# A change to a kernel

A Trainium2 kernel in Tile for eight cores. Each change is traced through the code before it is run; then its result is given, and at the end why.

## The inputs

From the reference program:

~~~python
kernel_name = 'mk_flamingo_gated_d1_seqx_r4_0554d2'
~~~

The reference program's inputs, by name, type and shape, before any split over the cores:

~~~text
x: bfloat16 [8, 256, 256]
ctx_768: bfloat16 [8, 120, 192]
g_xattn: bfloat16 [1]
g_ffn: bfloat16 [1]
L0_xattn_Wq: bfloat16 [256, 512]
L0_xattn_Wk: bfloat16 [192, 512]
L0_xattn_Wv: bfloat16 [192, 512]
L0_xattn_Wout: bfloat16 [512, 256]
L0_xattn_bout: bfloat16 [256]
L0_ffn_gate_w: bfloat16 [256, 8]
L0_ffn_w_gate: bfloat16 [8, 256, 512]
L0_ffn_w_up: bfloat16 [8, 256, 512]
L0_ffn_w_down: bfloat16 [8, 512, 256]
L0_ffn_ws_gate: bfloat16 [256, 512]
L0_ffn_ws_up: bfloat16 [256, 512]
L0_ffn_ws_down: bfloat16 [512, 256]
~~~

## The kernel

This version passes the check below.

~~~python
import concourse.bass as bass
from concourse import mybir
from concourse.libnrt import PhysicalAddress, get_dma_mask_from_physical, logical_to_physical_core_id
from concourse.masks import make_identity
F32 = mybir.dt.float32
BF16 = mybir.dt.bfloat16
ACT = mybir.ActivationFunctionType
ALU = mybir.AluOpType
AX = mybir.AxisListType
HEADS = 8
NCTX = 120
LN_EPS = 1e-5
TOPK_EPS = 1e-20
CAP = 128
def input_shard_spec():
    cores = ("core_a", "core_b", "hbm")
    return {"x": (cores, None, None), "ctx_768": (cores, None, None)}
def kernel(tc, ins, outs):
    nc = tc.nc
    out = outs[0]
    x = ins["x"]
    ctx = ins["ctx_768"]
    from contextlib import ExitStack
    with ExitStack() as es:
        cp = es.enter_context(tc.sbuf_pool(name="const", bufs=1))
        wp = es.enter_context(tc.sbuf_pool(name="work", bufs=1))
        hp = es.enter_context(tc.sbuf_pool(name="hid", bufs=6))
        pp = es.enter_context(tc.psum_pool(name="ps", bufs=6))
        rp = es.enter_context(tc.sbuf_pool(name="rest", bufs=1))
        yp = es.enter_context(tc.psum_pool(name="yps", bufs=1))
        def bank(dt=F32):
            n = 512 if dt == F32 else 1024
            return pp.tile([128, n], dt, name="bank", tag="bank")
        xs = cp.tile([128, 2, 256], BF16, name="xs")
        nc.sync.dma_start(out=xs[:], in_=x[0].rearrange("(p t) h -> p t h", t=2))
        cs = cp.tile([NCTX, 192], BF16, name="cs")
        nc.scalar.dma_start(out=cs[:], in_=ctx[0])
        wk = cp.tile([96, 2, 512], BF16, name="wk")
        nc.sync.dma_start(out=wk[:], in_=ins["L0_xattn_Wk"].rearrange("(p c) n -> p c n", c=2))
        wq = cp.tile([128, 2, 512], BF16, name="wq")
        nc.scalar.dma_start(out=wq[:], in_=ins["L0_xattn_Wq"].rearrange("(p c) n -> p c n", c=2))
        nc.scalar.preload_act_table_set("natural_log_exp_and_others")
        wo = cp.tile([128, 4, 256], BF16, name="wo")
        nc.sync.dma_start(out=wo[:], in_=ins["L0_xattn_Wout"].rearrange("(k p) n -> p k n", p=128))
        gx = cp.tile([128, 2], BF16, name="gx")
        nc.sync.dma_start(out=gx[:, 0:1], in_=ins["g_xattn"][:].partition_broadcast(128))
        nc.sync.dma_start(out=gx[:, 1:2], in_=ins["g_ffn"][:].partition_broadcast(128))
        wv = cp.tile([96, 2, 512], BF16, name="wv")
        nc.sync.dma_start(out=wv[:], in_=ins["L0_xattn_Wv"].rearrange("(p c) n -> p c n", c=2))
        gw = cp.tile([128, 2, 8], BF16, name="gw")
        nc.sync.dma_start(out=gw[:], in_=ins["L0_ffn_gate_w"].rearrange("(p c) e -> p c e", c=2))
        WG, WU, WD = [None] * 9, [None] * 9, [None] * 9
        def shared_in(dst, src, c, n, name):
            dst[0] = cp.tile([128, c, n], BF16, name=name)
            return dst[0], ins[src].rearrange("(p c) n -> p c n", c=c)
        def experts_in(dst, src, c, n, lo, hi):
            tile = cp.tile([128, hi - lo, c, n], BF16, name=f"{src}{lo}")
            for e in range(lo, hi):
                dst[e + 1] = tile[:, e - lo]
            nc.sync.dma_start(out=tile[:], in_=ins[src][lo:hi].rearrange("e (p c) n -> p e c n", c=c))
        for dst, src in ((WG, "L0_ffn_ws_gate"), (WU, "L0_ffn_ws_up")):
            t_, i_ = shared_in(dst, src, 2, 512, src)
            nc.sync.dma_start(out=t_[:], in_=i_)
        bo = cp.tile([1, 256], BF16, name="bo")
        nc.sync.dma_start(out=bo[:], in_=ins["L0_xattn_bout"][:].unsqueeze(0))
        boT = cp.tile([128, 2], BF16, name="boT")
        nc.sync.dma_start(out=boT[:], in_=ins["L0_xattn_bout"].rearrange("(p c) -> p c", c=2))
        experts_in(WG, "L0_ffn_w_gate", 2, 512, 0, 4)
        experts_in(WU, "L0_ffn_w_up", 2, 512, 0, 4)
        experts_in(WD, "L0_ffn_w_down", 4, 256, 0, 4)
        for lo in (4, 6):
            experts_in(WG, "L0_ffn_w_gate", 2, 512, lo, lo + 2)
            experts_in(WU, "L0_ffn_w_up", 2, 512, lo, lo + 2)
        td, di = shared_in(WD, "L0_ffn_ws_down", 4, 256, "wd0")
        nc.sync.dma_start(out=td[:, 0:2], in_=di[:, 0:2])
        experts_in(WD, "L0_ffn_w_down", 4, 256, 4, 6)
        experts_in(WD, "L0_ffn_w_down", 4, 256, 6, 8)
        nc.sync.dma_start(out=td[:, 2:4], in_=di[:, 2:4])
        order = es.enter_context(ExitStack())
        order.enter_context(
            tc.manual_schedule(
                engines={mybir.EngineType.PE, mybir.EngineType.Activation, mybir.EngineType.DVE, mybir.EngineType.Pool}
            )
        )
        ident = cp.tile([128, 128], BF16, name="ident")
        make_identity(nc, ident[:])
        ones = cp.tile([128, 128], BF16, name="ones")
        nc.vector.memset(ones[:], 1.0)
        eps = cp.tile([128, 1], F32, name="eps")
        nc.vector.memset(eps[:], LN_EPS)
        kbd = cp.tile([128, 4, 2, NCTX], BF16, name="kbd")
        nc.vector.memset(kbd[:], 0.0)
        vx = cp.tile([NCTX, 8, 65], BF16, name="vx")
        nc.vector.memset(vx[:, :, 64:65], 1.0)
        upper = cp.tile([128, 128], BF16, name="upper")
        nc.gpsimd.memset(upper[:], 1.0)
        nc.gpsimd.affine_select(
            out=upper[:], in_=upper[:], compare_op=ALU.is_gt, fill=0.0, base=0, pattern=[[1, 128]], channel_multiplier=-1
        )
        ioti = cp.tile([128, 256], mybir.dt.int32, name="ioti")
        nc.gpsimd.iota(ioti[:], pattern=[[1, 256]], base=1, channel_multiplier=0)
        iot = cp.tile([128, 256], BF16, name="iot")
        nc.gpsimd.tensor_copy(iot[:], ioti[:])
        every = cp.tile([128, 7, 2, 256], BF16, name="every")
        nc.gpsimd.memset(every[:], 0.0)
        ioth = cp.tile([128, 512], mybir.dt.float16, name="ioth")
        nc.gpsimd.iota(ioth[:], pattern=[[1, 512]], base=1, channel_multiplier=0, allow_small_or_imprecise_dtypes=True)
        yoP = cp.tile([128, 2, 640], BF16, name="yoP")
        nc.gpsimd.memset(yoP[:], 0.0)
        ones8 = cp.tile([128, 8], F32, name="ones8")
        nc.gpsimd.memset(ones8[:], 1.0)
        offx = wp.tile([128, 9], F32, name="offx")
        nc.gpsimd.memset(offx[:], 0.0)
        spare = yp.tile([128, 512], F32, name="spare", tag="yb0")
        def warm(n):
            for _ in range(n):
                nc.tensor.matmul(spare[:, 0:128], ones[:], ones[:], start=True, stop=True, skip_group_check=True)
        warm(19)
        st1 = wp.tile([128, 2, 6], F32, name="st1")
        mv1 = wp.tile([128, 2, 2], F32, name="mv1")
        rs1 = wp.tile([128, 2], F32, name="rs1")
        xn = wp.tile([128, 2, 256], BF16, name="xn")
        for t in range(2):
            nc.vector.bn_stats(out=st1[:, t, :], in_=xs[:, t, :])
            nc.vector.bn_aggr(out=mv1[:, t, :], in_=st1[:, t, :])
            nc.scalar.activation(rs1[:, t : t + 1], mv1[:, t, 1:2], ACT.Ln, bias=eps[:])
            nc.scalar.activation(rs1[:, t : t + 1], rs1[:, t : t + 1], ACT.Exp, scale=-0.5)
        pxr = bank(BF16)[:, 0:512].rearrange("p (c n) -> p c n", c=2)
        for t in range(2):
            for c in range(2):
                nc.tensor.transpose(pxr[:, c, t * 128 : (t + 1) * 128], xs[:, t, c::2], ident[:])
        pc = bank(BF16)
        pcv = pc[:96, 0:240].rearrange("p (c n) -> p c n", c=2)
        for c in range(2):
            nc.tensor.transpose(pcv[:, c, :], cs[:, c::2], ident[:NCTX, :NCTX])
        cT = cp.tile([96, 2, NCTX], BF16, name="cT")
        nc.vector.tensor_copy(cT[:], pcv)
        def normalize(t):
            nc.vector.tensor_scalar(
                xn[:, t, :], xs[:, t, :], mv1[:, t, 0:1], rs1[:, t : t + 1], ALU.subtract, ALU.mult
            )
        normalize(0)
        xsT = wp.tile([128, 2, 256], BF16, name="xsT")
        nc.vector.tensor_copy(xsT[:, 0, :], pxr[:, 0, :])
        nc.scalar.copy(xsT[:, 1, :], pxr[:, 1, :])
        normalize(1)
        tgc = wp.tile([128, 2], F32, name="tgc")
        tg2 = cp.tile([128, 2], F32, name="tg2")
        tgb = cp.tile([128, 256], BF16, name="tgb")
        nc.gpsimd.memset(tgb[:], 0.0)
        tgbT = wp.tile([128, 2], BF16, name="tgbT")
        warm(3)
        pks = [bank(), bank()]
        def keys(m):
            pkv = pks[m // 2][:, 0:240].rearrange("p (m n) -> p m n", m=2)
            for c in range(2):
                nc.tensor.matmul(pkv[:, m % 2, :], wk[:, c, m * 128 : (m + 1) * 128], cT[:, c, :], start=(c == 0), stop=(c == 1))
        def kcopy_half(m2, a, eng):
            pkv = pks[m2][:, 0:240].rearrange("p (m n) -> p m n", m=2)
            eng(kbd[64 * a : 64 * a + 64, 2 * m2 : 2 * m2 + 2, a, :], pkv[64 * a : 64 * a + 64])
        xT = wp.tile([128, 2, 256], BF16, name="xT")
        def x_t(t):
            ps = bank(BF16)
            for c in range(2):
                nc.tensor.transpose(ps[:, c * 128 : (c + 1) * 128], xn[:, t, c::2], ident[:])
            nc.vector.tensor_copy(xT[:, :, t * 128 : (t + 1) * 128], ps[:, 0:256].rearrange("p (c n) -> p c n", c=2))
        keys(0)
        keys(1)
        kcopy_half(0, 0, nc.scalar.copy)
        kcopy_half(0, 1, nc.scalar.copy)
        x_t(0)
        keys(2)
        keys(3)
        nc.vector.tensor_scalar(tgc[:], gx[:], 30.0, -30.0, ALU.min, ALU.max)
        nc.scalar.activation(tgc[:], tgc[:], ACT.Exp, scale=2.0)
        x_t(1)
        kcopy_half(1, 0, nc.scalar.copy)
        kcopy_half(1, 1, nc.vector.tensor_copy)
        nc.vector.tensor_scalar(tgc[:], tgc[:], 1.0, None, ALU.add)
        nc.vector.reciprocal(tgc[:], tgc[:])
        nc.vector.tensor_scalar(tg2[:], tgc[:], -2.0, 1.0, ALU.mult, ALU.add)
        qT = wp.tile([128, 4, 256], BF16, name="qT")
        def queries(t):
            ps = bank()
            for k in range(4):
                for c in range(2):
                    nc.tensor.matmul(
                        ps[:, k * 128 : (k + 1) * 128], wq[:, c, k * 128 : (k + 1) * 128], xT[:, c, t * 128 : (t + 1) * 128],
                        start=(c == 0), stop=(c == 1),
                    )
            return ps
        def query_copy(t, ps):
            for g in range(2):
                nc.scalar.mul(
                    qT[:, 2 * g : 2 * g + 2, t * 128 : (t + 1) * 128],
                    ps[:, g * 256 : (g + 1) * 256].rearrange("p (m n) -> p m n", m=2), 0.125,
                )
        woT = wp.tile([128, 2, 512], BF16, name="woT")
        wot = yp.tile([128, 1024], BF16, name="wot", tag="yb1")[:].rearrange("p (c n) -> p c n", c=2)
        def wout_t(c):
            for k in range(4):
                nc.tensor.transpose(wot[:, c, k * 128 : (k + 1) * 128], wo[:, k, c::2], ident[:])
            nc.scalar.copy(woT[:, c, :], wot[:, c, :])
        pq0 = queries(0)
        query_copy(0, pq0)
        pq1 = queries(1)
        negm = wp.tile([128, 2, 8], BF16, name="negm")
        eT = wp.tile([NCTX, 2, 8, 128], BF16, name="eT")
        att = wp.tile([128, 2, 512], BF16, name="att")
        rsum = wp.tile([128, 2, 8], F32, name="rsum")
        aT = wp.tile([128, 2, 4, 128], BF16, name="aT")
        pst, pav, pat = {}, {}, {}
        def maxes(t, g):
            psim = bank()
            for pr in range(2):
                k = g * 2 + pr
                nc.tensor.matmul(
                    psim[:, pr * 240 : (pr + 1) * 240], qT[:, k, t * 128 : (t + 1) * 128],
                    kbd[:, k].rearrange("p a n -> p (a n)"), start=True, stop=True,
                )
            nc.vector.tensor_reduce(
                out=negm[:, t, g * 4 : g * 4 + 4], in_=psim[:, 0:480].rearrange("p (h n) -> p h n", h=4),
                axis=AX.X, op=ALU.max, negate=True,
            )
        def sims(t, g):
            pst[t, g] = bank()
            for j in range(4):
                k, a = g * 2 + j // 2, j % 2
                nc.tensor.matmul(
                    pst[t, g][:NCTX, j * 128 : (j + 1) * 128], kbd[:, k, a, :], qT[:, k, t * 128 : (t + 1) * 128],
                    start=(j == 0), stop=False, skip_group_check=True,
                )
        def exps(t, g):
            for j in range(4):
                h = g * 4 + j
                nc.tensor.matmul(
                    pst[t, g][:NCTX, j * 128 : (j + 1) * 128], negm[:, t, h : h + 1].to_broadcast([128, NCTX]), ident[:],
                    start=False, stop=(j == 3), skip_group_check=True,
                )
            nc.scalar.activation(
                eT[:, t, g * 4 : g * 4 + 4, :], pst[t, g][:NCTX, :].rearrange("p (h n) -> p h n", h=4), ACT.Exp
            )
        def av(t, g):
            pav[t, g] = bank()
            for j in range(4):
                h = g * 4 + j
                nc.tensor.matmul(pav[t, g][:, j * 65 : (j + 1) * 65], eT[:, t, h, :], vx[:, h, :], start=True, stop=True)
        def norm(t, g):
            v = pav[t, g][:, 0:260].rearrange("p (h d) -> p h d", h=4)
            r = rsum[:, t, g * 4 : g * 4 + 4]
            nc.vector.reciprocal(r, v[:, :, 64])
            nc.vector.tensor_tensor(
                att[:, t, g * 256 : (g + 1) * 256].rearrange("p (h d) -> p h d", h=4),
                v[:, :, 0:64], r.unsqueeze(2).to_broadcast([128, 4, 64]), ALU.mult,
            )
        def att_t(t, g):
            pat[t, g] = bank(BF16)
            for k in range(2):
                kk = 2 * g + k
                nc.tensor.transpose(pat[t, g][:, k * 128 : (k + 1) * 128], att[:, t, kk * 128 : (kk + 1) * 128], ident[:])
        def att_copy(t, g, eng):
            eng(aT[:, t, 2 * g : 2 * g + 2, :], pat[t, g][:, 0:256].rearrange("p (k n) -> p k n", k=2))
        def wout(t, g):
            for k in range(2 * g, 2 * g + 2):
                nc.tensor.matmul(
                    po[t][:, 0:256], aT[:, t, k, :], wo[:, k, :], start=False, stop=(k == 3), skip_group_check=True
                )
        gws = wp.tile([128, 2, 8], F32, name="gws")
        gwc = wp.tile([128, 2, 2, 8], BF16, name="gwc")
        wps = wp.tile([128, 4, 8], F32, name="wps")
        wpr = wp.tile([128, 4, 2, 8], BF16, name="wpr")
        def high_low(dst, src, eng):
            eng.tensor_copy(dst[:, :, 0, :], src)
            eng.tensor_tensor(dst[:, :, 1, :], src, dst[:, :, 0, :], ALU.subtract)
        def flat(v):
            return v.rearrange("p a e -> p (a e)")
        def centre():
            ps = bank()
            for c in range(2):
                nc.tensor.matmul(ps[:, 0:8], ones[:], gw[:, c, :], start=(c == 0), stop=(c == 1))
            nc.vector.scalar_tensor_tensor(
                gws[:], ps[:, 0:8].unsqueeze(1).to_broadcast([128, 2, 8]), -1.0 / 256.0, gw[:], ALU.mult, ALU.add
            )
            high_low(gwc, gws[:], nc.gpsimd)
        lg = {}
        def wprime():
            ps = bank()[:, 0:64].rearrange("p (k n) -> p k n", k=4)
            for k in range(4):
                for c in range(2):
                    nc.tensor.matmul(
                        ps[:, k, :], woT[:, c, k * 128 : (k + 1) * 128], flat(gwc[:, c]), start=(c == 0), stop=(c == 1)
                    )
            nc.vector.tensor_reduce(
                out=wps[:], in_=ps.rearrange("p k (a e) -> p k e a", a=2), axis=AX.X, op=ALU.add
            )
            high_low(wpr, wps[:], nc.vector)
        def logits_x():
            lg["ps"] = bank()[:, 0:32].rearrange("p (t n) -> p t n", t=2)
            for c in range(2):
                nc.tensor.matmul(
                    lg["ps"], tgbT[:, c : c + 1].to_broadcast([128, 128]),
                    flat(gwc[:, c]).unsqueeze(1).to_broadcast([128, 2, 16]), start=(c == 0), stop=False, skip_group_check=True,
                )
            for t in range(2):
                for c in range(2):
                    nc.tensor.matmul(
                        lg["ps"][:, t, :], xsT[:, c, t * 128 : (t + 1) * 128], flat(gwc[:, c]),
                        start=False, stop=False, skip_group_check=True,
                    )
        def logits_a(t, g):
            for k in range(2 * g, 2 * g + 2):
                nc.tensor.matmul(
                    lg["ps"][:, t, :], aT[:, t, k, :], flat(wpr[:, k]), start=False, stop=(k == 3), skip_group_check=True
                )
        def residual(dst, t, start):
            nc.tensor.matmul(dst, ident[:], xs[:, t, :], start=start, stop=False, skip_group_check=True)
            nc.tensor.matmul(dst, ones[:], tgb[:], start=False, stop=False, skip_group_check=True)
        maxes(0, 0)
        query_copy(1, pq1)
        maxes(0, 1)
        wout_t(0)
        pv = bank()
        for c in range(2):
            nc.tensor.matmul(pv[:NCTX, :], cT[:, c, :], wv[:, c, :], start=(c == 0), stop=(c == 1))
        nc.scalar.activation(
            vx[:, :, 0:64], pv[:NCTX, :].rearrange("p (h d) -> p h d", h=8), ACT.Copy, scale=tg2[:NCTX, 0:1]
        )
        nc.gpsimd.tensor_scalar(tgb[0:1, :], bo[:], tg2[0:1, 0:1], None, ALU.mult)
        nc.gpsimd.tensor_scalar(tgbT[:], boT[:], tg2[:, 0:1], None, ALU.mult)
        wus = cp.tile([128, 2, 512], BF16, name="wus")
        nc.gpsimd.tensor_scalar(wus[:], WU[0][:], tg2[:, 1:2], 1.0, ALU.mult, ALU.mult)
        maxes(1, 0)
        sims(0, 0)
        exps(0, 0)
        maxes(1, 1)
        sims(0, 1)
        exps(0, 1)
        sims(1, 0)
        exps(1, 0)
        sims(1, 1)
        av(0, 0)
        exps(1, 1)
        av(0, 1)
        norm(0, 0)
        wout_t(1)
        po = [yp.tile([128, 512], F32, name=f"po{t}", tag=f"yb{t}") for t in range(2)]
        centre()
        norm(0, 1)
        av(1, 0)
        att_t(0, 0)
        residual(po[0][:, 0:256], 0, True)
        att_copy(0, 0, nc.scalar.copy)
        norm(1, 0)
        att_t(0, 1)
        att_copy(0, 1, nc.scalar.copy)
        av(1, 1)
        norm(1, 1)
        wprime()
        wout(0, 0)
        att_t(1, 0)
        att_copy(1, 0, nc.scalar.copy)
        wout(0, 1)
        logits_x()
        residual(po[1][:, 0:256], 1, True)
        att_t(1, 1)
        att_copy(1, 1, nc.scalar.copy)
        logits_a(0, 0)
        logits_a(0, 1)
        wout(1, 0)
        logits_a(1, 0)
        logits_a(1, 1)
        wout(1, 1)
        x2 = wp.tile([128, 2, 256], BF16, name="x2")
        st2 = wp.tile([128, 2, 6], F32, name="st2")
        mv2 = wp.tile([128, 2, 2], F32, name="mv2")
        rs2 = wp.tile([128, 2], F32, name="rs2")
        hrs = wp.tile([128, 2], F32, name="hrs")
        nmr = wp.tile([128, 2], F32, name="nmr")
        x2T = wp.tile([128, 2, 256], BF16, name="x2T")
        def stats2(t):
            nc.vector.bn_stats(out=st2[:, t, :], in_=po[t][:, 0:256])
            nc.vector.bn_aggr(out=mv2[:, t, :], in_=st2[:, t, :])
        def rstd2(t):
            nc.scalar.activation(rs2[:, t : t + 1], mv2[:, t, 1:2], ACT.Ln, bias=eps[:])
            nc.scalar.activation(rs2[:, t : t + 1], rs2[:, t : t + 1], ACT.Exp, scale=-0.5)
        def transposed(src, t, dst, eng):
            ps = bank(BF16)
            for c in range(2):
                nc.tensor.transpose(ps[:, c * 128 : (c + 1) * 128], src[:, t, c::2], ident[:])
            eng(dst[:, :, t * 128 : (t + 1) * 128], ps[:, 0:256].rearrange("p (c n) -> p c n", c=2))
        y = bank()[:].rearrange("p (t n) -> p t n", t=2)
        def again(t, steps):
            terms = [(ident[:], xs[:, t, :]), (ones[:], tgb[:])] + [(aT[:, t, k, :], wo[:, k, :]) for k in range(4)]
            for i in steps:
                nc.tensor.matmul(
                    y[:, t, :], *terms[i], start=(t == 0 and i == 0), stop=False, skip_group_check=True
                )
        def negmean(t):
            nc.vector.scalar_tensor_tensor(nmr[:, t : t + 1], mv2[:, t, 0:1], -1.0, rs2[:, t : t + 1], ALU.mult, ALU.mult)
        def second_norm(t):
            nc.scalar.activation(
                x2[:, t, :], po[t][:, 0:256], ACT.Identity, bias=nmr[:, t : t + 1], scale=rs2[:, t : t + 1]
            )
        lgs = wp.tile([128, 2, 8], F32, name="lgs")
        mx = wp.tile([128, 2, 8], F32, name="mx")
        mr = wp.tile([128, 2, 8], F32, name="mr")
        mask = wp.tile([128, 2, 8], BF16, name="mask")
        again(0, range(6))
        stats2(0)
        rstd2(0)
        nc.vector.tensor_reduce(out=lgs[:], in_=lg["ps"].rearrange("p t (a e) -> p t e a", a=2), axis=AX.X, op=ALU.add)
        negmean(0)
        second_norm(0)
        for t in range(2):
            nc.vector.max(out=mx[:, t, :], in_=lgs[:, t, :])
        stats2(1)
        rstd2(1)
        nc.vector.memset(mx[:, :, 2:8], 3.0e38)
        for t in range(2):
            nc.vector.match_replace(out=mr[:, t, :], in_to_replace=mx[:, t, :], in_values=lgs[:, t, :], imm_value=-3.0e38)
        nc.vector.tensor_tensor(mask[:], mr[:], lgs[:], ALU.not_equal)
        nc.vector.tensor_scalar(x2[:, 1, :], po[1][:, 0:256], mv2[:, 1, 0:1], rs2[:, 1:2], ALU.subtract, ALU.mult)
        junk = wp.tile([128, 1], F32, name="junk")
        nc.scalar.activation(junk[:], rs2[:, 1:2], ACT.Silu)
        dl = wp.tile([128, 2, 8], F32, name="dl")
        ppos = bank()
        pposv = ppos[:, 0:16].rearrange("p (t e) -> p t e", t=2)
        nc.tensor.matmul(pposv[:, 0, :], upper[:], mask[:, 0, :], start=True, stop=True)
        nc.tensor.matmul(pposv[:, 1, :], ones[:], mask[:, 0, :], start=True, stop=False)
        nc.tensor.matmul(pposv[:, 1, :], upper[:], mask[:, 1, :], start=False, stop=True)
        for t in range(2):
            nc.tensor.matmul(ppos[:, 32:40], ones[:], mask[:, t, :], start=(t == 0), stop=(t == 1))
        again(1, range(2))
        slot = wp.tile([128, 2, 8], F32, name="slot")
        nc.vector.scalar_tensor_tensor(slot[:], pposv, 1.0, mask[:], ALU.add, ALU.mult)
        cnt = wp.tile([1, 8], mybir.dt.int32, name="cnt")
        tot = wp.tile([1, 9], mybir.dt.int32, name="tot")
        G = cp.tile([128, 8, 2, CAP], BF16, name="G")
        def onehot(e):
            for t in range(2):
                nc.vector.tensor_scalar(G[:, e, t, :], iot[:, 0:CAP], slot[:, t, e : e + 1], None, ALU.is_equal)
        def onehot_pool(e):
            for t in range(2):
                nc.gpsimd.tensor_scalar(G[:, e, t, :], iot[:, 0:CAP], slot[:, t, e : e + 1], None, ALU.is_equal)
        onehot(0)
        nc.vector.tensor_scalar(cnt[:], ppos[0:1, 32:40], float(CAP), 1.0, ALU.min, ALU.max)
        transposed(x2, 0, x2T, nc.vector.tensor_copy)
        nc.vector.tensor_tensor(dl[:], lgs[:], mx[:, :, 0:1].to_broadcast([128, 2, 8]), ALU.subtract)
        nc.vector.scalar_tensor_tensor(
            dl[:], dl[:], 0.5, rs2[:].unsqueeze(2).to_broadcast([128, 2, 8]), ALU.mult, ALU.mult
        )
        transposed(x2, 1, x2T, nc.scalar.copy)
        for e in range(2, 8):
            onehot_pool(e)
        onehot(1)
        nc.vector.tensor_copy(tot[:, 0:8], ppos[0:1, 32:40])
        nc.vector.tensor_tensor_scan(offx[:, 1:9], ones8[:], ppos[:, 32:40], 0.0, ALU.mult, ALU.add)
        oint = wp.tile([1, 8], mybir.dt.int32, name="oint")
        nc.vector.tensor_copy(oint[:], offx[0:1, 0:8])
        nc.vector.tensor_reduce(out=tot[:, 8:9], in_=ppos[0:1, 32:40], axis=AX.X, op=ALU.max)
        xgp = bank()
        gbank, ubank = [bank(), bank()], [bank(), bank()]
        sp = yp.tile([128, 512], F32, name="sp", tag="yb0")
        yop = yp.tile([128, 512], F32, name="yop", tag="yb1")
        sgs, hids = {}, {}
        def activate(key, b):
            sgs[key] = hp.tile([128, 512], BF16, name="sg", tag="sg")
            nc.scalar.activation(sgs[key][:], gbank[b][:], ACT.Silu)
        def product(key, b):
            hids[key] = hp.tile([128, 512], BF16, name="hd", tag="hd")
            nc.vector.tensor_tensor(hids[key][:], ubank[b][:], sgs[key][:], ALU.mult)
        def shared_mm(half, ps, w):
            for j in range(2):
                for c in range(2):
                    nc.tensor.matmul(
                        ps[:, j * 256 : (j + 1) * 256], w[:, c, half * 2 + j :: 4], x2T[:, c, :], start=(c == 0), stop=(c == 1)
                    )
        xgs = {}
        def load_widths():
            _, ns = nc.values_load_multi_w_load_instructions(
                cnt[0:1, 0:8], engines=[mybir.EngineType.PE], min_val=1, max_val=CAP,
                skip_runtime_bounds_check_because="cnt is clamped to 1 .. CAP when it is written",
            )
            regs = [nc.tensor.shape_register(e) for e in range(8)]
            for e in range(0, 8, 4):
                nc.tensor.move_shape(regs[e : e + 4], [[(1, n)] for n in ns[e : e + 4]])
            return regs
        def gather(e, dynamic=True):
            for c in range(2):
                for t in range(2):
                    o, r = xgp[:, c * CAP : (c + 1) * CAP], G[:, e, t, :]
                    if dynamic:
                        o, r = o.shape_from_register(widths[e]), r.shape_from_register(widths[e])
                    nc.tensor.matmul(o, x2[:, t, c::2], r, start=(t == 0), stop=(t == 1), skip_group_check=True)
            xgs[e] = hp.tile([128, 2, CAP], BF16, name="xg", tag="xg")
            nc.scalar.copy(xgs[e][:], xgp[:, 0 : 2 * CAP].rearrange("p (c n) -> p c n", c=2))
        th = wp.tile([128, 2, 8], F32, name="th")
        pd = wp.tile([128, 2, 8], F32, name="pd")
        pe_ = wp.tile([128, 2, 8], F32, name="pe")
        pm = wp.tile([128, 2, 8], F32, name="pm")
        ss = wp.tile([128, 2, 2], F32, name="ss")
        den = wp.tile([128, 2], F32, name="den")
        rd = wp.tile([128, 2], F32, name="rd")
        wt = wp.tile([128, 2, 8], F32, name="wt")
        def weights():
            nc.vector.tensor_scalar(pd[:], th[:], -1.0, 1.0, ALU.mult, ALU.add)
            nc.vector.reciprocal(pd[:], pd[:])
            nc.vector.scalar_tensor_tensor(pe_[:], th[:], 1.0, pd[:], ALU.add, ALU.mult)
            nc.vector.tensor_tensor(pm[:], pe_[:], mask[:], ALU.mult)
            nc.vector.tensor_reduce(out=ss[:, 0, :], in_=pe_[:], axis=AX.X, op=ALU.add)
            nc.vector.tensor_reduce(out=ss[:, 1, :], in_=pm[:], axis=AX.X, op=ALU.add)
            nc.vector.scalar_tensor_tensor(den[:], ss[:, 0, :], TOPK_EPS, ss[:, 1, :], ALU.mult, ALU.add)
            nc.vector.reciprocal(rd[:], den[:])
            nc.vector.scalar_tensor_tensor(
                wt[:], pm[:], tg2[:, 1:2], rd[:].unsqueeze(2).to_broadcast([128, 2, 8]), ALU.mult, ALU.mult
            )
        mk = wp.tile([128, 2, 8], F32, name="mk")
        psl = wp.tile([128, 2, 8], F32, name="psl")
        smx = wp.tile([128, 2, 8], F32, name="smx")
        wab = wp.tile([128, 2, 2], F32, name="wab")
        scr = wp.tile([128, 8], F32, name="scr")
        sg2 = wp.tile([128, 2, 2, 512], BF16, name="sg2")
        sgw = wp.tile([128, 2, 512], BF16, name="sgw")
        ssb = wp.tile([128, 4, 256], BF16, name="ssb")
        def packed_slots():
            nc.vector.scalar_tensor_tensor(mk[:], slot[:], float(CAP), mask[:], ALU.is_le, ALU.mult)
            nc.vector.tensor_tensor(psl[:], slot[:], offx[:, 0:8].unsqueeze(1).to_broadcast([128, 2, 8]), ALU.add)
            nc.vector.tensor_tensor(psl[:], psl[:], mk[:], ALU.mult)
            for t in range(2):
                nc.vector.max(out=smx[:, t, :], in_=psl[:, t, :])
            for t in range(2):
                for j in range(2):
                    nc.vector.scalar_tensor_tensor(
                        scr[:], psl[:, t, :], smx[:, t, j : j + 1], wt[:, t, :], ALU.is_equal, ALU.mult,
                        accum_out=wab[:, t, j : j + 1],
                    )
        def scatter_rows(t):
            for j in range(2):
                nc.vector.tensor_scalar(
                    sg2[:, t, j, :], ioth[:], smx[:, t, j : j + 1], wab[:, t, j : j + 1], ALU.is_equal, ALU.mult
                )
            nc.gpsimd.tensor_tensor(sgw[:, t, :], sg2[:, t, 0, :], sg2[:, t, 1, :], ALU.add)
        def scatter_weights():
            v = xgp[:].bitcast(BF16).rearrange("p (q n) -> p q n", q=4)
            for q in range(4):
                for t in range(2):
                    nc.tensor.transpose(v[:, q, t * 128 : (t + 1) * 128], sgw[:, t, q * 128 : (q + 1) * 128], ident[:])
            nc.vector.tensor_copy(ssb[:], v)
        def shared_down(half):
            hd = hids[f"s{half}"]
            for j in range(2):
                m = half * 2 + j
                for t in range(2):
                    nc.tensor.matmul(
                        y[:, t, :], hd[:, j * 256 + t * 128 : j * 256 + (t + 1) * 128], WD[0][:, m, :],
                        start=False, stop=False, skip_group_check=True,
                    )
        def bank_of(e):
            return e % 2
        def gate_up(e):
            b = bank_of(e)
            for ps, w in ((gbank[b], WG[e + 1]), (ubank[b], WU[e + 1])):
                for m in range(4):
                    for c in range(2):
                        nc.tensor.matmul(
                            ps[:, m * CAP : (m + 1) * CAP].shape_from_register(widths[e]), w[:, c, m::4],
                            xgs[e][:, c, :].shape_from_register(widths[e]),
                            start=(c == 0), stop=(c == 1), skip_group_check=True,
                        )
            activate(e, b)
        def down(e):
            o = yot[e % 2][:, 0 : 2 * CAP].rearrange("p (c n) -> p c n", c=2)
            for c in range(2):
                for m in range(4):
                    d, r = o[:, c, :], hids[e][:, m * CAP : (m + 1) * CAP]
                    if e >= 2:
                        d, r = d.shape_from_register(widths[e]), r.shape_from_register(widths[e])
                    nc.tensor.matmul(
                        d, WD[e + 1][:, m, c * 128 : (c + 1) * 128], r, start=(m == 0), stop=(m == 3), skip_group_check=True
                    )
            if e == 0:
                _, offs[:] = nc.values_load_multi_w_load_instructions(
                    oint[0:1, 0:8], engines=[mybir.EngineType.Activation], min_val=0, max_val=512,
                    skip_runtime_bounds_check_because="sums of counts, 512 in all",
                )
            nc.scalar.copy(yoP[:, :, bass.ds(offs[e], CAP)], o)
        offs = []
        yot = [sp, yop]
        yos = wp.tile([128, 4, 256], BF16, name="yos")
        def turn(q):
            ps = [gbank[0], ubank[0], gbank[1], ubank[1]][q][:].bitcast(BF16)
            for c in range(2):
                nc.tensor.transpose(ps[:, c * 128 : (c + 1) * 128], yoP[:, c, q * 128 : (q + 1) * 128], ident[:])
            (nc.scalar.copy if q % 2 == 0 else nc.vector.tensor_copy)(yos[:, q, :], ps[:, 0:256])
        def scatter(q):
            for t in range(2):
                nc.tensor.matmul(
                    y[:, t, :], ssb[:, q, t * 128 : (t + 1) * 128], yos[:, q, :], start=False, stop=(q == 3), skip_group_check=True
                )
        trio = [mybir.EngineType.PE, mybir.EngineType.Activation, mybir.EngineType.DVE]
        bounded = "counts of 256 tokens"
        gather(0, dynamic=False)
        nc.scalar.activation(th[:], dl[:], ACT.Tanh)
        shared_mm(0, gbank[0], WG[0])
        activate("s0", 0)
        shared_mm(0, ubank[0], wus)
        widths = load_widths()
        gather(1)
        shared_mm(1, gbank[1], WG[0])
        activate("s1", 1)
        shared_mm(1, ubank[1], wus)
        product("s0", 0)
        weights()
        gate_up(0)
        product("s1", 1)
        packed_slots()
        product(0, 0)
        for i in range(1, 8):
            if i + 1 < 8:
                gather(i + 1)
            gate_up(i)
            if i == 7:
                product(6, 0)
            if i in (1, 2):
                again(1, range(2 * i, 2 * i + 2))
            if i == 6:
                most = nc.values_load(
                    tot[0:1, 8:9], engines=trio, min_val=0, max_val=256, skip_runtime_bounds_check_because=bounded
                )
            if i < 6:
                product(i, i % 2)
            if i in (1, 2):
                scatter_rows(i - 1)
            if i >= 2:
                down(i - 2)
            if i == 6:
                scatter_weights()
        down(6)
        product(7, 1)
        shared_down(0)
        shared_down(1)
        down(7)
        for q in range(4):
            turn(q)
        for q in range(4):
            scatter(q)
        def rest(e):
            g2 = rp.tile([128, 2, 128], BF16, name="g2", tag="g2")
            for t in range(2):
                nc.vector.tensor_scalar(g2[:, t, :], iot[:, CAP : CAP + 128], slot[:, t, e : e + 1], None, ALU.is_equal)
            for c in range(2):
                for t in range(2):
                    nc.tensor.matmul(xgp[:, c * 128 : (c + 1) * 128], x2[:, t, c::2], g2[:, t, :], start=(t == 0), stop=(t == 1))
            xg = rp.tile([128, 2, 128], BF16, name="xg2", tag="xg2")
            nc.scalar.copy(xg[:], xgp[:, 0:256].rearrange("p (c n) -> p c n", c=2))
            for ps, w in ((gbank[0], WG[e + 1]), (ubank[0], WU[e + 1])):
                for m in range(4):
                    for c in range(2):
                        nc.tensor.matmul(
                            ps[:, m * 128 : (m + 1) * 128], w[:, c, m::4], xg[:, c, :], start=(c == 0), stop=(c == 1)
                        )
            sg = rp.tile([128, 512], BF16, name="sg", tag="rsg")
            nc.scalar.activation(sg[:], gbank[0][:], ACT.Silu)
            hd = rp.tile([128, 512], BF16, name="hd", tag="rhd")
            nc.vector.tensor_tensor(hd[:], ubank[0][:], sg[:], ALU.mult)
            for t in range(2):
                nc.vector.tensor_scalar(g2[:, t, :], g2[:, t, :], wt[:, t, e : e + 1], None, ALU.mult)
                nc.tensor.matmul(sp[:, t * 128 : (t + 1) * 128], g2[:, t, :], ident[:], start=True, stop=True)
            sb = rp.tile([128, 2, 128], BF16, name="ssb", tag="rssb")
            nc.vector.tensor_copy(sb[:], sp[:, 0:256].rearrange("p (t n) -> p t n", t=2))
            for m in range(4):
                nc.tensor.matmul(
                    yop[:, 0:256], hd[:, m * 128 : (m + 1) * 128], WD[e + 1][:, m, :], start=(m == 0), stop=(m == 3)
                )
            yo = rp.tile([128, 256], BF16, name="yo", tag="ryo")
            nc.scalar.copy(yo[:], yop[:, 0:256])
            for t in range(2):
                nc.tensor.matmul(y[:, t, :], sb[:, t, :], yo[:], start=False, stop=True, skip_group_check=True)
        with tc.If(most > CAP, preferred_fallthrough_block=False):
            for e in range(8):
                n = nc.values_load(
                    tot[0:1, e : e + 1], engines=trio, min_val=0, max_val=256, skip_runtime_bounds_check_because=bounded
                )
                with tc.If(n > CAP):
                    rest(e)
        order.close()
        ob = wp.tile([128, 2, 256], BF16, name="ob")
        with tc.collective(replica_groups=[list(range(8))], shared_outs=[every[:]], sems=2) as cc:
            for t in range(2):
                nc.scalar.copy(ob[:, t, :], y[:, t, :])
            for arm in tc.SwitchCoreId([mybir.EngineType.Pool], n=128):
                rank = arm.logical % 8
                base = arm.logical - rank
                root = logical_to_physical_core_id(base, arm.node_id_4)
                if rank:
                    dst = PhysicalAddress.from_phys(root, node_id=arm.node_id_4)
                    for t in range(2):
                        cc.remote_dma(
                            every[:, rank - 1, t, :], ob[:, t, :], remote_sem=cc.sems[t],
                            pid=dst.pnc, routing_id=dst.rid,
                            dma_engine_mask=get_dma_mask_from_physical(arm.pa.phys, root),
                        )
                else:
                    inc = 0
                    for r in range(1, 8):
                        src = logical_to_physical_core_id(base + r, arm.node_id_4)
                        inc += bin(get_dma_mask_from_physical(src, root)).count("1")
                    cc.wait_entry_barrier(synchronizes=[every[:]])
                    for t in range(2):
                        cc.wait_inc(cc.sems[t], inc, acquire=[every[:, :, t, :]])
        ov = out.rearrange("r (p t) h -> p r t h", t=2)
        for t in range(2):
            nc.sync.dma_start(out=ov[:, 0, t, :], in_=ob[:, t, :])
            nc.scalar.dma_start(out=ov[:, 1:8, t, :], in_=every[:, :, t, :])
~~~

## The check

Each version is built for the chip and then run in the instruction-level simulator with its race detector on. The run must end, and the outputs must be finite and agree with the reference within bounds. A version can fail by a data race, a semaphore race, a deadlock, NaN or inf, wrong values, a read of memory that it has not written, or a refusal by the build. The simulator fills memory that was never written with NaN and refuses most reads of bytes that still belong to an earlier tile. Tile gives a tile its slot at its first write; tiles of one tag take their slots in the order in which the code first writes them, while other ready work may be reordered; a deadlock over slots is found when the kernel is built.

## Change 1, to the kernel above

~~~diff
--- before.py
+++ after.py
@@ -411,8 +411,12 @@
         nc.vector.tensor_reduce(out=lgs[:], in_=lg["ps"].rearrange("p t (a e) -> p t e a", a=2), axis=AX.X, op=ALU.add)
         negmean(0)
         second_norm(0)
+        dl = wp.tile([128, 2, 8], F32, name="dl")
+        pe_ = wp.tile([128, 2, 8], F32, name="pe")
+        ss = wp.tile([128, 2, 2], F32, name="ss")
         for t in range(2):
             nc.vector.max(out=mx[:, t, :], in_=lgs[:, t, :])
+        nc.vector.tensor_tensor(dl[:], lgs[:], mx[:, :, 0:1].to_broadcast([128, 2, 8]), ALU.subtract)
         stats2(1)
         rstd2(1)
         nc.vector.memset(mx[:, :, 2:8], 3.0e38)
@@ -420,9 +424,12 @@
             nc.vector.match_replace(out=mr[:, t, :], in_to_replace=mx[:, t, :], in_values=lgs[:, t, :], imm_value=-3.0e38)
         nc.vector.tensor_tensor(mask[:], mr[:], lgs[:], ALU.not_equal)
         nc.vector.tensor_scalar(x2[:, 1, :], po[1][:, 0:256], mv2[:, 1, 0:1], rs2[:, 1:2], ALU.subtract, ALU.mult)
+        for t in range(2):
+            nc.scalar.activation(
+                pe_[:, t, :], dl[:, t, :], ACT.Exp, scale=rs2[:, t : t + 1], accum_out=ss[:, 0, t : t + 1]
+            )
         junk = wp.tile([128, 1], F32, name="junk")
         nc.scalar.activation(junk[:], rs2[:, 1:2], ACT.Silu)
-        dl = wp.tile([128, 2, 8], F32, name="dl")
         ppos = bank()
         pposv = ppos[:, 0:16].rearrange("p (t e) -> p t e", t=2)
         nc.tensor.matmul(pposv[:, 0, :], upper[:], mask[:, 0, :], start=True, stop=True)
@@ -430,7 +437,7 @@
         nc.tensor.matmul(pposv[:, 1, :], upper[:], mask[:, 1, :], start=False, stop=True)
         for t in range(2):
             nc.tensor.matmul(ppos[:, 32:40], ones[:], mask[:, t, :], start=(t == 0), stop=(t == 1))
-        again(1, range(2))
+        again(1, range(6))
         slot = wp.tile([128, 2, 8], F32, name="slot")
         nc.vector.scalar_tensor_tensor(slot[:], pposv, 1.0, mask[:], ALU.add, ALU.mult)
         cnt = wp.tile([1, 8], mybir.dt.int32, name="cnt")
@@ -445,11 +452,7 @@
         onehot(0)
         nc.vector.tensor_scalar(cnt[:], ppos[0:1, 32:40], float(CAP), 1.0, ALU.min, ALU.max)
         transposed(x2, 0, x2T, nc.vector.tensor_copy)
-        nc.vector.tensor_tensor(dl[:], lgs[:], mx[:, :, 0:1].to_broadcast([128, 2, 8]), ALU.subtract)
-        nc.vector.scalar_tensor_tensor(
-            dl[:], dl[:], 0.5, rs2[:].unsqueeze(2).to_broadcast([128, 2, 8]), ALU.mult, ALU.mult
-        )
-        transposed(x2, 1, x2T, nc.scalar.copy)
+        transposed(x2, 1, x2T, nc.vector.tensor_copy)
         for e in range(2, 8):
             onehot_pool(e)
         onehot(1)
@@ -463,9 +466,13 @@
         sp = yp.tile([128, 512], F32, name="sp", tag="yb0")
         yop = yp.tile([128, 512], F32, name="yop", tag="yb1")
         sgs, hids = {}, {}
-        def activate(key, b):
-            sgs[key] = hp.tile([128, 512], BF16, name="sg", tag="sg")
-            nc.scalar.activation(sgs[key][:], gbank[b][:], ACT.Silu)
+        sgt = [wp.tile([128, 512], BF16, name=f"sg{b}") for b in range(2)]
+        def activate(key, b, dynamic=False):
+            sgs[key] = sgt[b]
+            o, i = (v[:].rearrange("p (m n) -> p m n", m=4) for v in (sgs[key], gbank[b]))
+            if dynamic:
+                o, i = o.shape_from_register(blocks[key]), i.shape_from_register(blocks[key])
+            nc.scalar.activation(o, i, ACT.Silu)
         def product(key, b):
             hids[key] = hp.tile([128, 512], BF16, name="hd", tag="hd")
             nc.vector.tensor_tensor(hids[key][:], ubank[b][:], sgs[key][:], ALU.mult)
@@ -478,13 +485,19 @@
         xgs = {}
         def load_widths():
             _, ns = nc.values_load_multi_w_load_instructions(
-                cnt[0:1, 0:8], engines=[mybir.EngineType.PE], min_val=1, max_val=CAP,
+                cnt[0:1, 0:8], engines=[mybir.EngineType.PE, mybir.EngineType.Activation], min_val=1, max_val=CAP,
                 skip_runtime_bounds_check_because="cnt is clamped to 1 .. CAP when it is written",
             )
             regs = [nc.tensor.shape_register(e) for e in range(8)]
+            blks = [nc.scalar.shape_register(e) for e in range(8)]
             for e in range(0, 8, 4):
                 nc.tensor.move_shape(regs[e : e + 4], [[(1, n)] for n in ns[e : e + 4]])
-            return regs
+                nc.scalar.move_shape(blks[e : e + 4], [[(1, n), (CAP, 4)] for n in ns[e : e + 4]])
+            _, offs = nc.values_load_multi_w_load_instructions(
+                oint[0:1, 0:8], engines=[mybir.EngineType.Activation], min_val=0, max_val=512,
+                skip_runtime_bounds_check_because="sums of counts, 512 in all",
+            )
+            return regs, blks, offs
         def gather(e, dynamic=True):
             for c in range(2):
                 for t in range(2):
@@ -494,26 +507,10 @@
                     nc.tensor.matmul(o, x2[:, t, c::2], r, start=(t == 0), stop=(t == 1), skip_group_check=True)
             xgs[e] = hp.tile([128, 2, CAP], BF16, name="xg", tag="xg")
             nc.scalar.copy(xgs[e][:], xgp[:, 0 : 2 * CAP].rearrange("p (c n) -> p c n", c=2))
-        th = wp.tile([128, 2, 8], F32, name="th")
-        pd = wp.tile([128, 2, 8], F32, name="pd")
-        pe_ = wp.tile([128, 2, 8], F32, name="pe")
         pm = wp.tile([128, 2, 8], F32, name="pm")
-        ss = wp.tile([128, 2, 2], F32, name="ss")
         den = wp.tile([128, 2], F32, name="den")
         rd = wp.tile([128, 2], F32, name="rd")
         wt = wp.tile([128, 2, 8], F32, name="wt")
-        def weights():
-            nc.vector.tensor_scalar(pd[:], th[:], -1.0, 1.0, ALU.mult, ALU.add)
-            nc.vector.reciprocal(pd[:], pd[:])
-            nc.vector.scalar_tensor_tensor(pe_[:], th[:], 1.0, pd[:], ALU.add, ALU.mult)
-            nc.vector.tensor_tensor(pm[:], pe_[:], mask[:], ALU.mult)
-            nc.vector.tensor_reduce(out=ss[:, 0, :], in_=pe_[:], axis=AX.X, op=ALU.add)
-            nc.vector.tensor_reduce(out=ss[:, 1, :], in_=pm[:], axis=AX.X, op=ALU.add)
-            nc.vector.scalar_tensor_tensor(den[:], ss[:, 0, :], TOPK_EPS, ss[:, 1, :], ALU.mult, ALU.add)
-            nc.vector.reciprocal(rd[:], den[:])
-            nc.vector.scalar_tensor_tensor(
-                wt[:], pm[:], tg2[:, 1:2], rd[:].unsqueeze(2).to_broadcast([128, 2, 8]), ALU.mult, ALU.mult
-            )
         mk = wp.tile([128, 2, 8], F32, name="mk")
         psl = wp.tile([128, 2, 8], F32, name="psl")
         smx = wp.tile([128, 2, 8], F32, name="smx")
@@ -522,18 +519,31 @@
         sg2 = wp.tile([128, 2, 2, 512], BF16, name="sg2")
         sgw = wp.tile([128, 2, 512], BF16, name="sgw")
         ssb = wp.tile([128, 4, 256], BF16, name="ssb")
-        def packed_slots():
+        def small():
+            nc.vector.tensor_tensor(pm[:], pe_[:], mask[:], ALU.mult)
             nc.vector.scalar_tensor_tensor(mk[:], slot[:], float(CAP), mask[:], ALU.is_le, ALU.mult)
             nc.vector.tensor_tensor(psl[:], slot[:], offx[:, 0:8].unsqueeze(1).to_broadcast([128, 2, 8]), ALU.add)
+            yield
+            nc.vector.tensor_reduce(out=ss[:, 1, :], in_=pm[:], axis=AX.X, op=ALU.add)
             nc.vector.tensor_tensor(psl[:], psl[:], mk[:], ALU.mult)
+            yield
+            nc.vector.scalar_tensor_tensor(den[:], ss[:, 0, :], TOPK_EPS, ss[:, 1, :], ALU.mult, ALU.add)
             for t in range(2):
                 nc.vector.max(out=smx[:, t, :], in_=psl[:, t, :])
+            nc.vector.reciprocal(rd[:], den[:])
+            yield
+            nc.vector.scalar_tensor_tensor(
+                wt[:], pm[:], tg2[:, 1:2], rd[:].unsqueeze(2).to_broadcast([128, 2, 8]), ALU.mult, ALU.mult
+            )
+            yield
             for t in range(2):
                 for j in range(2):
                     nc.vector.scalar_tensor_tensor(
                         scr[:], psl[:, t, :], smx[:, t, j : j + 1], wt[:, t, :], ALU.is_equal, ALU.mult,
                         accum_out=wab[:, t, j : j + 1],
                     )
+            yield
+        smalls = small()
         def scatter_rows(t):
             for j in range(2):
                 nc.vector.tensor_scalar(
@@ -567,7 +577,7 @@
                             xgs[e][:, c, :].shape_from_register(widths[e]),
                             start=(c == 0), stop=(c == 1), skip_group_check=True,
                         )
-            activate(e, b)
+            activate(e, b, dynamic=True)
         def down(e):
             o = yot[e % 2][:, 0 : 2 * CAP].rearrange("p (c n) -> p c n", c=2)
             for c in range(2):
@@ -578,13 +588,7 @@
                     nc.tensor.matmul(
                         d, WD[e + 1][:, m, c * 128 : (c + 1) * 128], r, start=(m == 0), stop=(m == 3), skip_group_check=True
                     )
-            if e == 0:
-                _, offs[:] = nc.values_load_multi_w_load_instructions(
-                    oint[0:1, 0:8], engines=[mybir.EngineType.Activation], min_val=0, max_val=512,
-                    skip_runtime_bounds_check_because="sums of counts, 512 in all",
-                )
             nc.scalar.copy(yoP[:, :, bass.ds(offs[e], CAP)], o)
-        offs = []
         yot = [sp, yop]
         yos = wp.tile([128, 4, 256], BF16, name="yos")
         def turn(q):
@@ -600,44 +604,41 @@
         trio = [mybir.EngineType.PE, mybir.EngineType.Activation, mybir.EngineType.DVE]
         bounded = "counts of 256 tokens"
         gather(0, dynamic=False)
-        nc.scalar.activation(th[:], dl[:], ACT.Tanh)
         shared_mm(0, gbank[0], WG[0])
         activate("s0", 0)
         shared_mm(0, ubank[0], wus)
-        widths = load_widths()
+        widths, blocks, offs = load_widths()
         gather(1)
+        next(smalls)
         shared_mm(1, gbank[1], WG[0])
         activate("s1", 1)
+        next(smalls)
         shared_mm(1, ubank[1], wus)
         product("s0", 0)
-        weights()
+        next(smalls)
         gate_up(0)
+        gather(2)
         product("s1", 1)
-        packed_slots()
-        product(0, 0)
+        next(smalls)
         for i in range(1, 8):
-            if i + 1 < 8:
-                gather(i + 1)
             gate_up(i)
-            if i == 7:
-                product(6, 0)
-            if i in (1, 2):
-                again(1, range(2 * i, 2 * i + 2))
+            if i + 2 < 8:
+                gather(i + 2)
             if i == 6:
                 most = nc.values_load(
                     tot[0:1, 8:9], engines=trio, min_val=0, max_val=256, skip_runtime_bounds_check_because=bounded
                 )
-            if i < 6:
-                product(i, i % 2)
-            if i in (1, 2):
-                scatter_rows(i - 1)
+            product(i - 1, (i - 1) % 2)
+            if i == 1:
+                next(smalls)
+            if i in (2, 3):
+                scatter_rows(i - 2)
             if i >= 2:
                 down(i - 2)
-            if i == 6:
-                scatter_weights()
         down(6)
+        scatter_weights()
+        shared_down(0)
         product(7, 1)
-        shared_down(0)
         shared_down(1)
         down(7)
         for q in range(4):
~~~

### Trace

1. The diff, hunk by hunk.
 - h1: `dl`, `pe_`, `ss` are created earlier, and the `dl` subtraction moves to just after the `max` loop.
 - h2: two ScalarE `Exp` calls write `pe_` and, by `accum_out`, `ss[:, 0, t]`. The old `dl` tile goes.
 - h3: `again(1, range(6))` on bank `y`.
 - h4: the 0.5*rs2 scaling of `dl` goes, and the second `transposed` evacuates on VectorE.
 - h5: tag `sg` of `hp` is replaced by two `wp` tiles `sg0`, `sg1`. `activate` may take a register shape.
 - h6: `load_widths` also loads ACT values and shapes `[(1, n), (CAP, 4)]`, and loads `oint`.
 - h7, h8: `th`, `pd`, `weights` and `packed_slots` go; the generator `small` replaces them.
 - h9, h10: `gate_up` calls dynamic `activate`; `offs` leaves `down`.
 - h11: main loop order: gathers, products, `scatter_rows`, `scatter_weights`, `shared_down`.

2. Does `dl` read `mx` before the memset spoils it? The memset covers `mx[:, :, 2:8]`, while the subtraction reads column 0. Both `max` calls precede it in the code, and `lgs` is already reduced. The operands are SBUF F32 on VectorE. The value is right.

3. Is the new weight the same number? Formerly th = tanh(0.5*dl*rs2) and pe = (1+th)/(1-th), which equals exp(dl*rs2). The new call computes Exp(scale*dl) with `scale=rs2[:, t : t + 1]`. `rstd2(1)` is written before it, so both columns of `rs2` exist. dl is at most 0, so pe lies in [0, 1] with a 1 at the maximum, and no overflow arises. The old denominator 1-th was the weaker form.

4. `ss[:, 0, t]` formerly came from a reduction of `pe_` over its last axis. The accumulator output adds the results along the free dim, as the Trainium skill's activation-table page states, and each call covers `pe_[:, t, :]`, eight elements. Two calls fill columns 0 and 1, exactly what `den` reads as `ss[:, 0, :]`. `ss[:, 1, :]` is written by `small` before `den`. No column is left unwritten. The Exp calls stand before `junk`'s Silu, next to the Ln/Exp work of `rstd2`, so the preloaded set still serves.

5. `again(1, ...)`: formerly steps 0-1, then 2-3 at i=1 and 4-5 at i=2. Now 0 through 5 go at once, and the loop's call is deleted. Six terms, each once. `start` is true only for t=0, i=0, so the bank's bits were cleared once by `again(0)`; no second clear appears. `aT[:, 1, ...]` was read already by `wout(1, 0)` and `wout(1, 1)`, so it is written.

6. PSUM slots. `bank()` has 6. At `gather(0)`, `y`, `xgp`, two `gbank` and two `ubank` need six. `ppos` readers (`slot`, `cnt`, `tot`, `offx`, the max) all precede that point, and `transposed` still ends in a copy, only on VectorE, whose queue holds those readers anyway. No reader of a leaving bank comes after a write that needs the slot.

7. Do `sg0` and `sg1` share one slot of `wp` (bufs=1)? The passing `experts_in` makes several permanent tiles through one variable `tile` with differing `name` and no tag in a bufs=1 pool, so names separate tags here. `sg2` is another name, and `rest` uses `rp`. Space falls: six 1 KiB `sg` buffers go, two come.

8. Partial writes: dynamic `activate(e)` writes n columns in each of four 128-column blocks, while `product` reads all 512. Are the other columns written? `activate("s0", 0)` and `activate("s1", 1)` run with `dynamic=False` and fill `sgt[0]` and `sgt[1]`. `shared_mm(…, ubank[b], wus)` fills both `ubank` halves, 2 x 256 columns. So product(0) and product(1) see finite stale columns. `down(0)` and `down(1)` read `hids` in full to fill `yot`; stale results land in `yoP` past the expert's count, where the next copy overwrites them or they lie past 512, as before.

9. Shape legality: `[(1, n), (CAP, 4)]` against a `p (m n)` view with m=4, n=128: inner step 1 count n, outer step 128 count 4. Both operands have that pattern, in elements, one bf16 SBUF and one F32 PSUM. PE's form `[(1, n)]` is innermost alone, so innermost first is consistent. n is clamped to 1..128 by `cnt`. The Trainium skill does not say how many shape registers ScalarE has; nothing printed shows a limit. `blocks[key]` has integer keys 0..7, as only `gate_up` passes `dynamic=True`.

10. Reuse of `sgt[b]` and `ubank[b]`: activate(0,0) follows product("s0",0); activate(1,1) at i=1 follows product("s1",1). At i=2, gate_up(2) follows product(0,0), issued at i=1. At i=7, gate_up(7) follows product(5,1), issued at i=6; product(6,0) then follows, and product(7,1) after the loop. Each overwrite stands after its last reader in the code, so Tile orders it.

11. Tag `hd`, 6 slots: s0 and s1 live until the end. At trip i, product(i-1) is written before down(i-2), leaving s0, s1, i-2, i-1 live: four. If slots rotated, hid 4 would need s0's slot; but the earlier version also held s0 past product(4), and slots come from a free pool. Before product(7), down(6) and shared_down(0) have freed more.

12. Gathers: 0, 1, 2 are issued before the loop; trip i issues gather(i+2), up to 7 at i=5. gate_up(i) therefore always finds `xgs[i]`. PE at gather(3) waits for the ACT copy of `xgs[2]`, queued behind activate(0); activate(0) waits on gate_up(0) and product("s0"). At i=2, gate_up(2) waits product(0), which waits activate(0). No back edge appears. `scatter_weights` now follows the loop, past the last copy from `xgp`.

13. Generator: five yields, five `next` calls (three before gate_up(0), one before the loop, one at i=1). `wt` is made in the fourth part, `wab` in the fifth, and `scatter_rows` starts at i=2. `sgw` is ready for `scatter_weights`, and `ssb` before `scatter`. `pm` is read by `rest` nowhere; `wt` is written.

14. `offs`: loaded on ACT from `oint`, written before `gather(0)`. The kernel-level unpacking binds it for `down`. `most` at i=6 reads `tot`, untouched.

15. No fault stands. The riskiest new access is `product` reading all of `sgt[b]` after a partial ScalarE write; the full `activate("s0", 0)` and `activate("s1", 1)` close it. What remains is builder acceptance of the ScalarE shape registers, which the lines do not contradict. A pass is forecast.

Verdict before the run: it passes the check (chance of passing: 84 in 100).

### Result

The version passed the check.

## Why change 1 passed

A near version read memory that it had not written, or went out of bounds:

~~~text
concourse.bass_interp.WorkerFailure: Worker process crashed during simulation: 1 (exit code 1), 2 (exit code 1), 3 (exit code 1), 4 (exit code 1), 5 (exit code 1), 6 (exit code 1), 7 (exit code 1), 8 (exit code 1)
Worker 1 raised RuntimeError: Attempt to read data for sbuf tensor sg_698 (id: 101) accessed memory that's partially uninitialized
(The other workers' errors are in this exception's `raised`, and on stderr.)
~~~

From that version to this one:

~~~diff
--- before.py
+++ after.py
@@ -467,6 +467,7 @@
         yop = yp.tile([128, 512], F32, name="yop", tag="yb1")
         sgs, hids = {}, {}
+        sgt = [wp.tile([128, 512], BF16, name=f"sg{b}") for b in range(2)]
         def activate(key, b, dynamic=False):
-            sgs[key] = hp.tile([128, 512], BF16, name="sg", tag="sg")
+            sgs[key] = sgt[b]
             o, i = (v[:].rearrange("p (m n) -> p m n", m=4) for v in (sgs[key], gbank[b]))
             if dynamic:
~~~

The place most likely to break is `product`, which reads all of `sgs[key][:]`, 512 columns. After the change `activate(e, b, dynamic=True)` writes only n columns in each of four 128-column blocks, n being the clamped count (1 to `CAP`).

`sgs[key] = sgt[b]` keeps this right. Both tiles last the whole kernel. `activate("s0", 0)` and `activate("s1", 1)` run with `dynamic=False` and fill all 512 columns before any `gate_up`, so later partial writes leave older finite values behind. The matching `ubank` halves are filled by `shared_mm`. Stale products stay past the expert's width: they are not read from `e >= 2`, and for the first two experts they land in `yoP` columns that the next copy covers or that lie past 512.

The near version took `hp.tile(..., tag="sg")` on every call, so each expert got a new tile, only part written where n is below `CAP`. Its message says a read of sbuf tensor `sg_698` "accessed memory that's partially uninitialized". The reading instruction is not named; likely it is the first expert's `product`. The deciding rule, that a new tile counts as unwritten, comes from the check's text and the message. Before the change ScalarE wrote the whole tile each time, which protected the same read.

The trace in hindsight. Step 8 decided it: it asked who writes the columns beyond n and closed that with the two full activations into `sgt[0]` and `sgt[1]`. The near version runs the same two activations; the exact difference is that here the later partial writes go to those same tiles. One aside is false: step 3 calls the old denominator 1-th the weaker form, but with dl at most 0 it lies between 1 and 2 and cannot vanish; the forecast does not rest on it. The other steps hold. The recounts hold: five yields and five `next` calls, 2 x 256 columns in each `ubank`, four live `hd` tiles at a middle trip, gather(7) at i=5. Step 7 inferred separate slots for `sg0` and `sg1` from `experts_in`, and step 15 left the ScalarE shape registers to builder acceptance. The pass settles that the build accepts those registers and that the two tiles work as needed; chip behaviour is not run. The trace named no fault.

To carry over. When a write is narrowed to a register-held width while its reader still takes the whole tile, check that the same tile, not a new one per call, was once written in full before the first narrow write.
